# A change to a kernel

A Trainium2 kernel in raw Bass. Each change is traced through the code before it is run; then its result is given, and at the end why.

## The inputs

The reference program's inputs, by name, type and shape:

~~~text
x: float32 [4, 512, 512]
fside_BxS2xS2_0: float32 [4, 512, 512]
ctx_1024: float32 [4, 512, 256]
L0_attn_in_proj_weight: float32 [2048, 512]
L0_attn_conv1d_weight: float32 [1024, 1, 4]
L0_attn_x_proj_weight: float32 [160, 1024]
L0_attn_dt_proj_weight: float32 [1024, 128]
L0_attn_dt_proj_bias: float32 [1024]
L0_attn_A_log: float32 [1024, 16]
L0_attn_D: float32 [1024]
L0_attn_out_proj_weight: float32 [512, 1024]
L0_ffn_gate_w: float32 [16, 512]
L0_ffn_w1: float32 [16, 128, 512]
L0_ffn_w2: float32 [16, 512, 128]
L0_ffn_w3: float32 [16, 128, 512]
L0_ffn_ws_gate: float32 [512, 512]
L0_ffn_ws_up: float32 [512, 512]
L0_ffn_ws_down: float32 [512, 512]
L0_ffn_shared_gate_w: float32 [1, 512]
~~~

## The kernel

This version passes the check below. Parts that the changes do not touch are left out, as marked.

~~~python
from contextlib import ExitStack
import numpy as np
import concourse.bass as bass
from concourse import mybir
F32 = mybir.dt.float32
BF16 = mybir.dt.bfloat16
U32 = mybir.dt.uint32
ALU = mybir.AluOpType
ACT = mybir.ActivationFunctionType
AX = mybir.AxisListType
P = 128
B = 4
T = 512
D = 512
DI = 1024
NS = 16
# ... lines 17 to 21 left out
TT = T // P
KD = D // P
NBLK = DI // P
STEPS = 2
BLK_Q = NBLK // STEPS
EXP_Q = (NE + NSH) // STEPS
CN = 2
CHUNKS = NS // CN
CH_Q = BLK_Q * CHUNKS
W_RING = 4
SLOTS_E = 2
SHARED_Q = NSH // STEPS
EW = 2 * D + D
EPS_LN = 1e-5
# ... lines 36 to 41 stand in the diff
ITEMS = ([("xi", m) for m in range(8)] + [("z", 0), ("z", 1), ("bc", 0), ("dt", 0), ("z", 2), ("z", 3)]
         + [("dl", j) for j in range(8)] + [("z", m) for m in range(4, 8)])
W_ITEMS = [it for it in ITEMS if it[0] in ("xi", "z")]
W_USES = len(W_ITEMS) + NBLK
PHASES = [("g", 0), ("u", 0)]
for _i in range(1, EXP_Q):
    PHASES += [("g", _i), ("u", _i), ("d", _i - 1)]
PHASES += [("d", EXP_Q - 1)]
MLP = [("stats0", 0), ("norm0", 1), ("reduce0", 3), ("diag0", 4), ("scales0", 6), ("integers0", 8),
       ("transposed0", 10), ("h", 11), ("act", 12), ("reduce1", 13), ("diag1", 14), ("scales1", 15),
# ... lines 52 to 57 stand in the diff
def build(nc, x, w_in, conv_w, xp_w, dt_w, dt_b, a_log, d_skip, out_w, gu_w, gu_wT, dn_w, dn_wT, gate_w,
          exp_w, out):
    with ExitStack() as ctx:
        def sb(name, shape, dt=F32):
            return ctx.enter_context(nc.sbuf_tensor(name, shape, dt))
        def sem(name):
            return ctx.enter_context(nc.semaphore(name))
        bc_dram = nc.dram_tensor("bc_dram", (2 * NS, T), F32, kind="Internal").ap()
        comb_dram = nc.dram_tensor("comb_dram", (NE + 1, T), F32, kind="Internal").ap()
        ident = sb("ident", [P, P])
# ... lines 68 to 80 left out
        wst = sb("wst", [P, W_RING, 512])
        ew = sb("ew", [P, SLOTS_E, EW])
        comb_bc = sb("comb_bc", [P, SLOTS_E, T])
        x2 = sb("x2", [P, TT, D])
# ... lines 85 to 88 left out
        BB = sb("BB", [P, NS, T])
        CB = sb("CB", [P, NS, T])
        du = sb("du", [P, 1, T])
        work = sb("work", [P, 6144])
        pairs = sb("pairs", [P, 4, T])
# ... lines 94 to 103 left out
        dBu = work[:, 2048:6144].rearrange("p (s n t) -> p s n t", s=4, n=CN)
        xpad = work[:, 0:1030].rearrange("p (s t) -> p s t", s=2)
        xT = work[:, 2048:4096].rearrange("p (k t) -> p k t", k=KD)
        xn = work[:, 4096:6144].rearrange("p (k t) -> p k t", k=TT)
# ... lines 108 to 110 left out
        guwT = BB[:, 0:4, :]
        guw = CB[:, 0:4, :]
# ... lines 113 to 117 left out
        dnw = CB[:, 8:10, :].rearrange("p a (b i) -> p (a b) i", b=2)
        dnwT = CB[:, 10:12, :]
# ... lines 120 to 134 left out
        bank = [ctx.enter_context(nc.psum_tensor(f"bank{i}", [P, 512], F32)) for i in range(8)]
        acc = bank[0:4]
        accb = [t[:, :].bitcast(BF16) for t in acc]
        G, U = bank[4], bank[5]
        Y = [bank[6], bank[7]]
# ... lines 140 to 146 stand in the diff
            "ex_ready comb_ready comb_ps cT_ready comb_out init linkA linkAN linkLN linkX linkG linkO linkS linkSP sp_e_ready relu_ready sp_inv_ready sp_err_ready sum_ready").split()}
        w_in_s = [sem(f"w_in{i}") for i in range(W_RING)]
        ew_up = [sem(f"ew_up{i}") for i in range(SLOTS_E)]
        ew_down = [sem(f"ew_down{i}") for i in range(SLOTS_E)]
        bcast = [sem(f"bcast{i}") for i in range(4)]
        def wait(eng, name, value):
            s = S[name] if isinstance(name, str) else name
            if not isinstance(value, int) or value > 0:
                eng.wait_ge(s, value)
        class Chain:
            def __init__(self, eng, name, base):
                self.eng, self.sem, self.base, self.n = eng, S[name], base, 0
            def mark(self, ins):
                self.n += 1
                ins.then_inc(self.sem, 1)
            def wait(self):
                self.eng.wait_ge(self.sem, self.base + self.n)
            def __call__(self, ins):
                self.mark(ins)
                self.wait()
# ... lines 167 to 175 left out
        def _(sp):
            for dst, src in ((cw, conv_w), (dtb, dt_b), (dsk, d_skip), (A_sb, a_log), (xpw, xp_w),
                             (dtw, dt_w), (gatew, gate_w)):
                sp.dma_start(dst[:], src).then_inc(S["const_in"], 16)
            def batch_x(b):
                return x[bass.ds(b, 1), :, :].rearrange("o (t p) d -> p (o t) d", p=P)
            def weight(b, n, src):
                m = n - W_RING
                if m < 0:
                    wait(sp, "o_used", NBLK * b + m + 1)
                elif m < len(W_ITEMS):
                    sp.wait_ge(S["a_ps"], len(ITEMS) * b + ITEMS.index(W_ITEMS[m]) + 1)
# ... lines 188 to 201 stand in the diff
                        sp.wait_ge(S["bc_out"], 16 * b + 16)
                        wait(sp, "q_ready", 4 * TT * (b - 1) + 2 * TT)
                        broadcast(b, 0)
                wait(sp, "lin_ps", 2 * TT * b)
                broadcast(b, 1)
                wait(sp, "tr_done", 2 * b)
                broadcast(b, 2)
                if not isinstance(b, int):
                    comb_rows(b - 1)
                    sp.wait_ge(S["comb_out"], 16 * b)
                broadcast(b, 3)
            def broadcast(b, g):
                for half, dst in enumerate((BB, CB)):
                    rows = bc_dram[half * NS + 4 * g:half * NS + 4 * g + 4, :]
                    sp.dma_start(dst[:, 4 * g:4 * g + 4, :],
                                 rows.rearrange("n t -> (n t)").partition_broadcast(P)
                                 .rearrange("p (n t) -> p n t", n=4)).then_inc(bcast[g], 16)
            def load_e(be, jj):
                qe = STEPS * be + jj
                sp.wait_ge(S["comb_out"], 16 * be + 16)
                for i in range(EXP_Q):
                    routed = EXP_Q - SHARED_Q
                    e = jj * routed + i if i < routed else NE + jj * SHARED_Q + (i - routed)
                    src = exp_w[bass.ds(e, 1), :, :].rearrange("o p n -> p (o n)")
                    sp.wait_ge(S["u_done"], EXP_Q * qe + i + 1)
                    sp.dma_start(ew[:, i % SLOTS_E, 0:2 * D], src[:, 0:2 * D]).then_inc(ew_up[i % SLOTS_E], 16)
                    sp.wait_ge(S["down_done"], EXP_Q * qe + i + 1)
                    sp.dma_start(ew[:, i % SLOTS_E, 2 * D:3 * D], src[:, 2 * D:3 * D]).then_inc(ew_down[i % SLOTS_E], 16)
# ... lines 230 to 262 stand in the diff
            nc.gpsimd.memset(ident[:], 0.0).then_inc(S["zero_done"], 1)
            nc.gpsimd.memset(ones[:], 1.0)
            nc.gpsimd.memset(zerob[:], 0.0)
            nc.gpsimd.memset(magic[:], MAGIC)
# ... lines 267 to 269 left out
            nc.gpsimd.affine_select(out=ident[:], in_=ident[:], compare_op=ALU.not_equal, fill=1.0, base=0,
                                    pattern=[[-1, P]], channel_multiplier=1).then_inc(S["ident_done"], 1)
            pool.wait_ge(S["ident_done"], 2)
            nc.gpsimd.tensor_copy(identb[:], ident[:]).then_inc(S["const_done"], 1)
            nc.gpsimd.iota(iota[:], pattern=[[1, NE]], base=0, channel_multiplier=0,
                           allow_small_or_imprecise_dtypes=True).then_inc(S["const_done"], 1)
            def power(ready, value, dst, src, exponent, done):
                pool.wait_ge(S[ready], value)
                nc.gpsimd.tensor_tensor(dst, src, exponent, ALU.pow).then_inc(S[done], 1)
            def norm(l):
                power("var_ready", l + 1, rstd[:], mv[:, :, 1], halfpow[:, 1, :], "rstd_ready")
            def mlp_step(b, k):
                if k == "stats0":
                    norm(2 * b)
                elif k in ("reduce0", "reduce1"):
# ... lines 285 to 287 left out
                elif k == "sum":
                    norm(2 * b + 1)
            def stage_a(b, mlp):
                power("a_var_ready", b + 1, a_rstd, a_mv[:, :, 1], halfpow[:, 1, :], "a_rstd_ready")
                for n, (kind, m) in enumerate(ITEMS):
                    if kind == "dl":
                        softplus(b, m)
                    if mlp:
                        mlp_steps(mlp_step, b - 1, n, 0)
            def step(b, jj, scan, experts):
                q = STEPS * b + jj
                qe = STEPS * (b - 1) + jj
                if scan:
# ... lines 301 to 303 left out
                def chunk(c):
                    jl, s, n0 = c // CHUNKS, c % 4, CN * (c % CHUNKS)
                    if c % CHUNKS == 0:
                        dj = delta[:, bass.ds(jj * BLK_Q + jl, 1), :].rearrange("p o t -> p (o t)")
                        uj = u[:, bass.ds(jj * BLK_Q + jl, 1), :].rearrange("p o t -> p (o t)")
                        pool.wait_ge(S["dbu_ready"], ONE + CH_Q * q + c)
                        nc.gpsimd.tensor_tensor(du[:, 0, :], dj, uj, ALU.mult).then_inc(S["du_ready"], 1)
                        pool.wait_ge(S["du_ready"], BLK_Q * q + jl + 1)
                    pool.wait_ge(bcast[n0 // 4], 32 * (b + 1))
                    pool.wait_ge(S["hs_ready"], CREDIT + CH_Q * q + c - 3)
                    nc.gpsimd.tensor_tensor(
                        dBu[:, s, :, :], du[:, 0:1, :].broadcast_to([P, CN, T]),
                        BB[:, n0:n0 + CN, :], ALU.mult).then_inc(S["dbu_ready"], 1)
                def gate(i):
                    pool.wait_ge(S["t2_done"], ONE + EXP_Q * qe + i + 1)
                    pool.wait_ge(S["down_done"], EXP_Q * qe + i + 1)
# ... lines 320 to 329 stand in the diff
                nc.gpsimd.tensor_tensor(delta[:, m, :], delta[:, m, :], sp_ln[m % 2], ALU.add
                                        ).then_inc(S["sum_ready"], 1)
                pool.wait_ge(S["sum_ready"], NBLK * b + m + 1)
# ... lines 333 to 335 left out
            stage_a(0, False)
            with pool.Fori(0, STEPS) as jj:
                step(0, jj, True, False)
            with pool.Fori(1, B) as b:
                stage_a(b, True)
                with pool.Fori(0, STEPS) as jj:
                    step(b, jj, True, True)
            whole_mlp(mlp_step, B - 1)
            with pool.Fori(0, STEPS) as jj:
                step(B, jj, False, True)
        @block.scalar
# ... lines 347 to 356 stand in the diff
                    if r >= 2:
                        sc.wait_ge(S["u_ready"], NBLK * b + r - 1)
                    nc.scalar.activation(etm[:, r % 2, :], u[:, m, :], ACT.Tanh).then_inc(S["th_ready"], 1)
                for n, (kind, m) in enumerate(ITEMS):
                    sc.wait_ge(S["a_ps"], len(ITEMS) * b + n + 1)
                    ps = bank[4 + n % 4]
                    if kind == "xi":
                        if m >= 2:
                            sc.wait_ge(S["conv_done"], NBLK * b + m - 1)
# ... lines 366 to 368 left out
                    elif kind == "z":
                        if m == 0:
                            tanh_x(NBLK - 1)
                            sc.wait_ge(S["u_ready"], NBLK * b + NBLK - 1)
                        elif m == 1:
                            sc.wait_ge(S["u_ready"], NBLK * b + NBLK)
                        else:
                            sc.wait_ge(S["z_ready"], NBLK * b + m - 1)
                        nc.scalar.activation(etm[:, m % 2, :], ps[:, :], ACT.Tanh, scale=0.5
                                             ).then_inc(S["th_ready"], 1)
                    elif kind == "bc":
                        nc.scalar.copy(bcS, ps[0:2 * NS, :]).then_inc(S["bc_ready"], 1)
                    elif kind == "dt":
                        nc.scalar.copy(dtT, ps[:, :]).then_inc(S["dt_ready"], 1)
                    else:
                        s = m % 2
                        if m < 2:
                            sc.wait_ge(S["conv_done"], NBLK * (b + 1))
                        else:
                            sc.wait_ge(S["delta_ready"], NBLK * b + m - 1)
                        nc.scalar.activation(sp_e[s], ps[:, :], ACT.Abs, bias=dtb[:, m:m + 1]
                                             ).then_inc(S["linkSP"], 1)
                        sc.wait_ge(S["linkSP"], 2 * (NBLK * b + m) + 1)
                        nc.scalar.activation(sp_e[s], sp_e[s], ACT.Exp, scale=-1.0).then_inc(S["sp_e_ready"], 1)
                        sc.wait_ge(S["sp_e_ready"], NBLK * b + m + 1)
# ... lines 394 to 396 left out
                        sc.wait_ge(S["linkSP"], 2 * (NBLK * b + m) + 2)
# ... lines 398 to 401 left out
            def step(b, jj, scan, experts):
                q = STEPS * b + jj
                qe = STEPS * (b - 1) + jj
                if scan:
                    sc.wait_ge(S["delta_ready"], NBLK * (b + 1))
                def chunk(c):
                    jl, s, n0 = c // CHUNKS, c % 2, CN * (c % CHUNKS)
                    dj = delta[:, bass.ds(jj * BLK_Q + jl, 1), 1:T].rearrange("p o t -> p (o t)")
                    sc.wait_ge(S["scan_done"], 2 + CH_Q * q + c - 1)
# ... lines 411 to 413 left out
                    ins.then_inc(S["da_ready"], 1)
                def tanh_g(i):
                    sc.wait_ge(S["g_done"], EXP_Q * qe + i + 1)
                    sc.wait_ge(S["t1_done"], ONE + EXP_Q * qe + i)
                    nc.scalar.activation(etm[:, 0, :], G[:, :], ACT.Tanh, scale=0.5).then_inc(S["eth_ready"], 1)
                for p in range(CH_Q):
                    if scan:
                        chunk(p)
                    if experts and p >= 1 and p - 1 < len(PHASES) and PHASES[p - 1][0] == "g":
                        tanh_g(PHASES[p - 1][1])
            def magic_rows(b, layer, src_x, src_w):
                sc.wait_ge(S["rinv_ready"], 2 * b + layer + 1)
                for i in range(2 * TT):
                    src = (src_x if i < TT else src_w)[:, i % TT, :]
                    nc.scalar.activation(src, src, ACT.Identity, scale=rr[:, 2, i:i + 1], bias=magic[:, 0:1]
                                         ).then_inc(S["mg_ready"], 1)
            def weight_scales(b, layer):
                sc.wait_ge(S["wsc_ps"], 2 * b + layer + 1)
                nc.scalar.copy(wsc, acc[2][:, :]).then_inc(S["wsc_ready"], 1)
            def mlp_step(b, k):
                if k == "scales0":
                    magic_rows(b, 0, x1n, guw)
                elif k == "integers0":
                    weight_scales(b, 0)
                elif k == "h":
                    for t in range(TT):
                        sc.wait_ge(S["h_ready"], TT * b + t + 1)
                        nc.scalar.activation(hth[:, t, :], x1n[:, t, 0:INT], ACT.Tanh, scale=0.5
                                             ).then_inc(S["hth_ready"], 1)
                elif k == "scales1":
                    magic_rows(b, 1, act, dnw)
                elif k == "integers1":
                    weight_scales(b, 1)
                elif k == "x3":
                    sc.wait_ge(S["tr_done"], 2 * b + 2)
                    for i in range(KD):
                        nc.scalar.copy(x3T[:, i, :], acc[i][:, :]).then_inc(S["x3_ready"], 1)
                elif k == "logits":
                    sc.wait_ge(S["ex_arg"], b + 1)
                    nc.scalar.activation(pr[:, 0, :, :], pr[:, 0, :, :], ACT.Exp)
                    nc.scalar.activation(gm[:, 3, :], lg[:, :, NE], ACT.Exp, scale=-1.0).then_inc(S["ex_ready"], 1)
# ... lines 455 to 476 stand in the diff
            ve.wait_ge(S["const_in"], 16 * 7)
            V.tensor_scalar(cw[:], cw[:], 0.5, None, ALU.mult).then_inc(S["init"], 1)
            ve.wait_ge(S["a_exp"], 1)
            V.tensor_scalar(A_sb[:], A_sb[:], -1.0, None, ALU.mult).then_inc(S["init"], 1)
# ... lines 481 to 484 left out
            def norm_stats(l, src, st, mv, var_ready, link):
                for t in range(TT):
                    link.mark(V.bn_stats(st[:, t, :], src[:, t, :]))
                link.wait()
# ... lines 489 to 491 left out
                link.wait()
                V.tensor_scalar(mv[:, :, 1], mv[:, :, 1], EPS_LN, None, ALU.add).then_inc(S[var_ready], 1)
                assert link.n == LINKS["LN"], ("LN", link.n)
            def norm_apply(l, src, dst, mv, rstd, var_ready, rstd_ready, xn_ready):
                ve.wait_ge(S[rstd_ready], l + 1)
                ve.wait_ge(S[var_ready], l + 1)
# ... lines 498 to 504 stand in the diff
                norm_apply(b, xn, xn, a_mv, a_rstd, "a_var_ready", "a_rstd_ready", "a_xn_ready")
                link(V.memset(xpad[:, :, 0:TAPS - 1], 0.0))
# ... lines 507 to 512 stand in the diff
                    link(V.tensor_scalar(u[:, m, :], xp[:, 0:T], cw[:, m, 0:1], None, ALU.mult))
                    for j in range(1, TAPS):
                        ins = V.scalar_tensor_tensor(out=u[:, m, :], in0=xp[:, j:j + T], scalar=cw[:, m, j:j + 1],
                                                     in1=u[:, m, :], op0=ALU.mult, op1=ALU.add)
# ... lines 517 to 519 left out
                def silu_x(m):
                    ve.wait_ge(S["th_ready"], 2 * NBLK * b + m + 1)
                    V.scalar_tensor_tensor(out=u[:, m, :], in0=etm[:, m % 2, :], scalar=1.0, in1=u[:, m, :],
                                           op0=ALU.add, op1=ALU.mult).then_inc(S["u_ready"], 1)
                def silu_z(m, n):
                    ve.wait_ge(S["th_ready"], 2 * NBLK * b + NBLK + m + 1)
                    V.scalar_tensor_tensor(out=zg[:, m, :], in0=etm[:, m % 2, :], scalar=1.0,
                                           in1=bank[4 + n % 4][:, :], op0=ALU.add, op1=ALU.mult
                                           ).then_inc(S["z_ready"], 1)
                def softplus(m):
                    s = m % 2
                    ve.wait_ge(S["sp_e_ready"], NBLK * b + m + 1)
                    link(V.tensor_scalar(sp_err[s], sp_e[s], 1.0, -1.0, ALU.add, ALU.add))
# ... lines 533 to 535 left out
                for n, (kind, m) in enumerate(ITEMS):
# ... lines 537 to 540 left out
                    elif kind == "z":
# ... lines 542 to 544 left out
                    elif kind == "dl":
                        softplus(m)
                    if mlp:
# ... lines 548 to 550 left out
                assert link.n == LINKS["A"], ("A", link.n)
            def step(b, jj, scan, experts):
                q = STEPS * b + jj
                qe = STEPS * (b - 1) + jj
                if scan:
                    ve.wait_ge(S["linkA"], LINKS["A"] * (b + 1))
                def scan_chunk(c):
                    s = c % 4
                    ve.wait_ge(S["da_ready"], CH_Q * q + c + 1)
                    ve.wait_ge(S["dbu_ready"], ONE + CH_Q * q + c + 1)
                    state = dBu[:, s, :, :].rearrange("p n t -> p (n t)")
                    V.tensor_tensor_scan(state, dA[:, c % 2, :, :].rearrange("p n t -> p (n t)"), state,
                                         0.0, ALU.mult, ALU.add).then_inc(S["scan_done"], 1)
                def product(c):
                    s, n0 = c % 4, CN * (c % CHUNKS)
                    ve.wait_ge(S["scan_done"], 2 + CH_Q * q + c + 1)
                    ve.wait_ge(bcast[n0 // 4], 32 * (b + 1))
                    V.tensor_tensor(dBu[:, s, :, :], dBu[:, s, :, :], CB[:, n0:n0 + CN, :], ALU.mult
                                    ).then_inc(S["prod_done"], 1)
# ... lines 570 to 583 stand in the diff
                    V.scalar_tensor_tensor(out=zjl, in0=ujl, scalar=0.5, in1=zjl, op0=ALU.mult, op1=ALU.mult
                                           ).then_inc(S["y_done"], 1)
                def expert_gate(i):
                    ve.wait_ge(S["eth_ready"], EXP_Q * qe + i + 1)
                    ve.wait_ge(S["hm_ready"], ONE + EXP_Q * qe + i)
                    V.scalar_tensor_tensor(out=etm[:, 1, :], in0=etm[:, 0, :], scalar=1.0, in1=G[:, :],
                                           op0=ALU.add, op1=ALU.mult).then_inc(S["t1_done"], 1)
                def expert_up(i):
                    ve.wait_ge(S["u_done"], DOWN_CREDIT + EXP_Q * qe + i + 1)
                    ve.wait_ge(S["t1_done"], ONE + EXP_Q * qe + i + 1)
                    V.tensor_tensor(etm[:, 1, :], etm[:, 1, :], U[:, :], ALU.mult).then_inc(S["t2_done"], 1)
                for p in range(CH_Q + 1):
# ... lines 596 to 608 stand in the diff
                            expert_gate(PHASES[p - 2][1])
                        if 2 <= p < len(PHASES) + 2 and PHASES[p - 2][0] == "u":
                            expert_up(PHASES[p - 2][1])
            def finish(be):
                ve.wait_ge(S["moe_done"], be + 1)
                for t in range(TT):
                    V.tensor_tensor(x2[:, t, :], x2[:, t, :], acc[t][:, :], ALU.add).then_inc(S["fin_done"], 1)
            class Quant:
                def __init__(self, b, layer):
                    self.b, self.layer, self.r = b, layer, 2 * b + layer
                    self.x, self.w, self.wT = ((x1n, guw, guwT), (act, dnw, dnwT))[layer]
                    self.width = (D, INT)[layer]
                    self.kt = self.width // P
                def link(self, first):
                    before = sum(QUANT_LINKS[0]) if self.layer else 0
                    return Chain(ve, "linkX", sum(map(sum, QUANT_LINKS)) * self.b + before
                                 + sum(QUANT_LINKS[self.layer][:first]))
                def reduce(self):
# ... lines 627 to 638 left out
                    link.wait()
# ... lines 640 to 654 left out
                def scales(self):
                    link = self.link(2)
                    ve.wait_ge(S["sbc_ps"], self.r + 1)
                    for src, row, r0 in ((self.w, acc[0], TT), (self.x, acc[1], 0)):
                        for t in range(TT):
                            link.mark(V.tensor_tensor(src[:, t, :], src[:, t, :], row[:, 0:self.width], ALU.mult))
                        link.wait()
                        for t in range(TT):
                            link.mark(V.tensor_reduce(rr[:, 0, r0 + t:r0 + t + 1], src[:, t, :], AX.X, ALU.max,
                                                      apply_absolute_value=True))
                    link.wait()
                    link(V.tensor_scalar(rr[:, 1, :], rr[:, 0, :], EPS_Q, 1.0 / QMAX, ALU.max, ALU.mult))
                    V.reciprocal(rr[:, 2, :], rr[:, 1, :]).then_inc(S["rinv_ready"], 1)
                    for t in range(TT):
                        V.tensor_scalar(dg[:, t, :], ident[:], rr[:, 1, TT + t:TT + t + 1], None, ALU.mult
                                        ).then_inc(S["wdiag_ready"], 1)
                    assert link.n == QUANT_LINKS[self.layer][2], ("scales", link.n)
                def integers(self):
                    for i in range(2 * TT):
                        ve.wait_ge(S["mg_ready"], 2 * TT * self.r + i + 1)
                        src, o = (self.x if i < TT else self.w)[:, i % TT, :], (i % TT) * self.width
                        V.tensor_scalar(q_rows[i // TT][:, o:o + self.width], src, MAGIC, QMAX,
# ... lines 677 to 685 left out
                    ve.wait_ge(S["lin_ps"], TT * self.r + t + 1)
                    V.scalar_tensor_tensor(out=x1n[:, t, :], in0=acc[t][:, :], scalar=rr[:, 1, t:t + 1], in1=wsc,
                                           op0=ALU.mult, op1=ALU.mult).then_inc(S[ready], 1)
            def residual(b):
                ve.wait_ge(S["o_used"], NBLK * (b + 1))
                ve.wait_ge(S["x_res"], 16 * (b + 1))
                wait(ve, "out_done", 16 * b)
                for t in range(TT):
                    V.tensor_tensor(x2[:, t, :], x1n[:, t, :], acc[t][:, :], ALU.add).then_inc(S["linkO"], 1)
            def mlp_step(b, k):
                link_o = TT * 4 * b
                q = Quant(b, 1 if k.endswith("1") or k == "sum" else 0)
                if k == "stats0":
                    ve.wait_ge(S["linkO"], link_o + TT)
                    norm_stats(2 * b, x2, st, mv, "var_ready", Chain(ve, "linkLN", LINKS["LN"] * 2 * b))
                elif k in ("norm0", "norm1"):
                    norm_apply(2 * b + int(k[-1]), x2, x1n, mv, rstd, "var_ready", "rstd_ready", "xn_ready")
                elif k in ("reduce0", "reduce1"):
                    q.reduce()
                elif k in ("diag0", "diag1"):
                    q.diag()
                elif k in ("scales0", "scales1"):
                    q.scales()
                elif k in ("integers0", "integers1"):
                    q.integers()
                elif k in ("transposed0", "transposed1"):
                    q.transposed()
                elif k == "h":
# ... lines 714 to 716 left out
                elif k == "act":
                    for t in range(TT):
                        ve.wait_ge(S["hth_ready"], TT * b + t + 1)
                        V.scalar_tensor_tensor(out=act[:, t, :], in0=hth[:, t, :], scalar=1.0, in1=x1n[:, t, 0:INT],
                                               op0=ALU.add, op1=ALU.mult).then_inc(S["linkO"], 1)
# ... lines 722 to 725 left out
                elif k == "sum":
# ... lines 727 to 729 left out
                    for t in range(TT):
                        ve.wait_ge(S["linkO"], link_o + 2 * TT + t + 1)
                        V.tensor_tensor(x2[:, t, :], x2[:, t, :], x1n[:, t, :], ALU.add).then_inc(S["linkO"], 1)
# ... lines 733 to 740 left out
            def logits(b):
# ... lines 742 to 747 left out
                assert link.n == LINKS["G"][0], ("G0", link.n)
            def router(b):
                link = Chain(ve, "linkG", sum(LINKS["G"]) * b + LINKS["G"][0])
                ve.wait_ge(S["ex_ready"], b + 1)
                link(V.tensor_reduce(gm[:, 1, :], pr[:, 0, :, :], AX.X, ALU.add))
                link(V.reciprocal(gm[:, 2, :], gm[:, 1, :]))
                link.mark(V.tensor_tensor(pr[:, 0, :, :], pr[:, 0, :, :], rows(gm[:, 2, :]), ALU.mult))
                link.wait()
# ... lines 756 to 758 left out
                link.wait()
# ... lines 760 to 762 left out
                link.wait()
                link(V.tensor_copy(topf[:, 0, :, :], topi[:, :, 0:2]))
                link(V.tensor_tensor(gm[:, 4, :], top[:, :, 0], top[:, :, 1], ALU.add))
# ... lines 766 to 773 left out
                    link(V.tensor_tensor(pr[:, 1 + i, :, :], pr[:, 1 + i, :, :], rows(topf[:, 1, :, i]), ALU.mult))
                link(V.tensor_tensor(comb[:, :, 0:NE], pr[:, 1, :, :], pr[:, 2, :, :], ALU.add))
                link(V.tensor_scalar(gm[:, 3, :], gm[:, 3, :], 1.0, None, ALU.add))
# ... lines 777 to 792 stand in the diff
            finish(B - 1)
        @block.tensor
        def _(pe):
            mm = nc.tensor.matmul
            pe.wait_ge(S["const_in"], 16 * 7)
            pe.wait_ge(S["const_done"], 2)
            def norm_transposes(l, src, dst, xn_ready, done):
                for t in range(TT):
                    pe.wait_ge(S[xn_ready], TT * l + t + 1)
# ... lines 802 to 809 stand in the diff
                for kind, m in ITEMS:
                    freed.append({"xi": ("xpad_ready", NBLK * b + m + 1), "z": ("z_ready", NBLK * b + m + 1),
                                  "bc": ("bc_ready", b + 1), "dt": ("dt_ready", b + 1),
                                  "dl": ("relu_ready", NBLK * b + m + 1)}[kind])
                for n, (kind, m) in enumerate(ITEMS):
                    if mlp and n > 0:
                        mlp_steps(mlp_step, b - 1, n - 1, PE_BEHIND - 1)
                    ps = bank[4 + n % 4]
                    if n >= 4:
                        pe.wait_ge(S[freed[n - 4][0]], freed[n - 4][1])
                    if kind in ("xi", "z"):
                        pe.wait_ge(w_in_s[used % W_RING], 16 * (W_USES // W_RING * b + used // W_RING + 1))
                        for k in range(KD):
                            ins = mm(ps[:, :], wst[:, used % W_RING, k * P:(k + 1) * P], xT[:, k, :],
                                     start=(k == 0), stop=(k == KD - 1))
                        used += 1
                    elif kind == "bc":
                        pe.wait_ge(S["u_ready"], NBLK * (b + 1))
                        for k in range(NBLK):
                            ins = mm(ps[0:2 * NS, :], xpw[:, k, DTR:DTR + 2 * NS], u[:, k, :],
                                     start=(k == 0), stop=(k == NBLK - 1))
                    elif kind == "dt":
                        for k in range(NBLK):
                            ins = mm(ps[:, :], xpw[:, k, 0:DTR], u[:, k, :], start=(k == 0), stop=(k == NBLK - 1))
                    else:
                        pe.wait_ge(S["dt_ready"], b + 1)
                        ins = mm(ps[:, :], dtw[:, m * P:(m + 1) * P], dtT, start=True, stop=True)
                    ins.then_inc(S["a_ps"], 1)
                if mlp:
                    mlp_steps(mlp_step, b - 1, len(ITEMS) - 1, PE_BEHIND - 1)
                pe.wait_ge(S["z_ready"], NBLK * (b + 1))
            def step(b, jj, scan, experts):
                q = STEPS * b + jj
# ... lines 843 to 853 stand in the diff
                        pe.wait_ge(ew_up[sl], 16 * (EXP_Q // SLOTS_E * qe + i // SLOTS_E + 1))
                        pe.wait_ge(S["t1_done"], ONE + EXP_Q * qe + i)
                    if kind == "u":
                        pe.wait_ge(S["t2_done"], ONE + EXP_Q * qe + i)
                    if kind in "gu":
                        o = 0 if kind == "g" else D
                        for k in range(KD):
                            ins = mm((G if kind == "g" else U)[:, :], ew[:, sl, o + k * P:o + (k + 1) * P], x3T[:, k, :],
                                     start=(k == 0), stop=(k == KD - 1))
                        ins.then_inc(S["g_done" if kind == "g" else "u_done"], 1)
                    else:
                        pe.wait_ge(S["hm_ready"], ONE + EXP_Q * qe + i + 1)
                        pe.wait_ge(ew_down[sl], 32 * (EXP_Q // SLOTS_E * qe + i // SLOTS_E + 1))
                        for t in range(TT):
# ... lines 868 to 878 stand in the diff
                for t in range(TT):
                    mm(acc[t][:, :], zerob[:], zeros4,
                       start=True, stop=False, skip_group_check=True)
            def experts_end():
                for t in range(TT):
                    ins = mm(acc[t][:, :], zerob[:], zeros4, start=False, stop=True, skip_group_check=True)
                ins.then_inc(S["moe_done"], 1)
            zeros4 = zerob[:, 0:P].rearrange("p (o c) -> p o c", o=1).broadcast_to([P, 4, P])
            def mlp_step(b, k):
                layer = int(k[-1]) if k[-1] in "01" else 0
                r, kt = 2 * b + layer, (KD, 2)[layer]
                if k in ("norm0", "norm1"):
                    norm_transposes(2 * b + layer, x1n, acc, "xn_ready", "tr_done")
                elif k in ("diag0", "diag1"):
                    pe.wait_ge(S["diag_ready"], 2 * (KD + 2) * b + (2 * (KD + 2) if layer else 2 * KD))
                    for dst, d0 in ((acc[0], 0), (acc[1], 4)):
                        for i in range(kt):
                            ins = mm(dst[:, i * P:(i + 1) * P], ones[:], dg[:, d0 + i, :], start=True, stop=True)
                    ins.then_inc(S["sbc_ps"], 1)
                elif k in ("scales0", "scales1"):
                    pe.wait_ge(S["wdiag_ready"], TT * (r + 1))
                    for i in range(TT):
                        ins = mm(acc[2][:, i * P:(i + 1) * P], ones[:], dg[:, i, :], start=True, stop=True)
                    ins.then_inc(S["wsc_ps"], 1)
                elif k in ("integers0", "integers1"):
# ... lines 904 to 915 left out
                elif k in ("transposed0", "transposed1"):
                    pe.wait_ge(S["qT_ready"], 2 * r + 2)
                    for t in range(TT):
                        for f in range(kt):
                            ins = mm(acc[t][:, :], q_cols[0][:, f * T + t * P:f * T + (t + 1) * P],
                                     q_cols[1][:, f * T:(f + 1) * T], start=(f == 0), stop=(f == kt - 1))
                        ins.then_inc(S["lin_ps"], 1)
                elif k == "act":
                    for t in range(TT):
                        pe.wait_ge(S["a_ready"], TT * b + t + 1)
                        for f in range(INT // P):
                            ins = nc.tensor.transpose(acc[f][:, t * P:(t + 1) * P], act[:, t, f * P:(f + 1) * P],
                                                      ident[:])
                    ins.then_inc(S["xc_ps"], 1)
                elif k == "x3":
                    pe.wait_ge(S["x3_ready"], KD * (b + 1))
                    for t in range(TT):
                        for f in range(KD):
                            ins = mm(acc[0][:, t * (NE + 1):(t + 1) * (NE + 1)], x3T[:, f, t * P:(t + 1) * P],
                                     gatew[:, f, :], start=(f == 0), stop=(f == KD - 1))
                    ins.then_inc(S["lg_ps"], 1)
                elif k == "router":
                    pe.wait_ge(S["comb_ready"], b + 1)
# ... lines 939 to 965 stand in the diff
                step(B, jj, False, True)
            experts_end()
def kernel(**a):
# ... lines 969 to 985 left out
    arrays = {
# ... lines 987 to 995 left out
        "gu_w": np.stack([tiles(w) for w in gu]),
        "gu_wT": np.stack([cols(w) for w in gu]),
        "dn_w": np.stack([tiles(w) for w in dn]),
        "dn_wT": np.stack([cols(w) for w in dn]),
# ... lines 1000 to 1011 left out
~~~

## The check

Each version is built for the chip and then run in the instruction-level simulator with its race detector on. The run must end, and the outputs must be finite and agree with the reference within bounds. A version can fail by a data race, a semaphore race, a deadlock, NaN or inf, wrong values, a read of memory that it has not written, or a refusal by the build. The simulator fills memory that was never written with NaN and refuses most reads of bytes that still belong to an earlier tile.

## Change 1, to the kernel above

~~~diff
--- before.py
+++ after.py
@@ -36,6 +36,11 @@
 EPS_Q = 1e-6
 QMAX = 127.0
 MAGIC = 1.5 * 2.0 ** 23
+QUADS = CHUNKS // 2
+QUAD_Q = CH_Q // 2
+QUADS_V = 2
+QUADS_P = QUAD_Q - QUADS_V
+TWO = 2
 CREDIT = 4
 ONE = 1
 DOWN_CREDIT = SLOTS_E
@@ -52,6 +57,7 @@
        ("integers1", 16), ("transposed1", 18), ("sum", 19), ("norm1", 20), ("x3", 21), ("logits", 22),
        ("router", 24)]
 PE_BEHIND = 3
+NSUM_BEHIND = 2
 TH_ORDER = [("xi", m) for m in range(8)] + [("z", m) for m in range(8)]
 LINKS = {"A": 42, "LN": 8, "G": (2, 22)}
 QUANT_LINKS = ((4 + 4 + 2, 2, 17), (2 + 2 + 2, 2, 17))
@@ -140,7 +146,7 @@
         S = {n: sem(n) for n in (
             "const_in a_var_ready a_rstd_ready a_xn_ready a_tr_done zero_done ident_done const_done a_exp x_in x_res var_ready rstd_ready xn_ready tr_done xT_ready a_ps "
             "xpad_ready conv_done th_ready u_ready z_ready bc_ready bc_out dt_ready delta_ready "
-            "du_ready dbu_ready da_ready scan_done prod_done hs_ready nsum_done y_done "
+            "quad_ready quad_v_ready du_ready dbu_ready da_ready scan_done prod_done hs_ready nsum_done y_done "
             "g_done u_done eth_ready t1_done t2_done hm_ready down_done moe_done fin_done out_done "
             "o_used xw_in xc_ps s_arg s_pow diag_ready sbc_ps rinv_ready wdiag_ready mg_ready wsc_ps "
             "wsc_ready q_ready qT_ps qT_ready lin_ps h_ready hth_ready a_ready x3_ready lg_ps ex_arg "
@@ -188,14 +194,17 @@
                 else:
                     sp.wait_ge(S["o_used"], NBLK * b + m - len(W_ITEMS) + 1)
                 sp.dma_start(wst[:, n % W_RING, :], src).then_inc(w_in_s[n % W_RING], 16)
-            def load_a(b):
+            def load_x(b):
                 wait(sp, "hs_ready", 0 if isinstance(b, int) else CREDIT + STEPS * CH_Q * b)
                 sp.dma_start(xn, batch_x(b)).then_inc(S["x_in"], 16)
+            def load_a(b):
                 n = 0
                 for kind, m in ITEMS:
                     if kind in ("xi", "z"):
                         weight(b, n, w_in[m + (NBLK if kind == "z" else 0)])
                         n += 1
+                        if n == W_RING and not isinstance(b, int):
+                            load_mlp(b - 1)
                     if (kind, m) == ("z", 3):
                         sp.wait_ge(S["bc_ready"], 1 + b)
                         sp.dma_start(bc_dram, bcS).then_inc(S["bc_out"], 16)
@@ -230,33 +239,36 @@
                     src = comb_dram[bass.ds(e, 1), :] if i < routed else comb_dram[NE:NE + 1, :]
                     sp.dma_start(comb_bc[:, i % SLOTS_E, :], src.rearrange("o t -> (o t)").partition_broadcast(P)
                                  ).then_inc(ew_down[i % SLOTS_E], 16)
-            def load_o(b):
+            def load_res(b):
                 sp.wait_ge(S["prod_done"], STEPS * CH_Q * (b + 1))
                 sp.dma_start(x1n, batch_x(b)).then_inc(S["x_res"], 16)
-                for k in range(NBLK):
+            def load_o(b, ks):
+                for k in ks:
                     weight(b, len(W_ITEMS) + k, out_w[k])
-                for dst, src in ((guw, gu_w), (guwT, gu_wT), (dnw, dn_w), (dnwT, dn_wT)):
+            def load_mlp(b):
+                for dst, src in ((guwT, gu_wT), (guw, gu_w), (dnw, dn_w), (dnwT, dn_wT)):
                     sp.dma_start(dst, src[bass.ds(b, 1)].rearrange("o p k n -> p (o k) n")
                                  ).then_inc(S["xw_in"], 16)
-            def store(be):
-                sp.wait_ge(S["fin_done"], TT * be + TT)
-                sp.dma_start(out[bass.ds(be, 1), :, :].rearrange("o (t p) d -> p (o t) d", p=P), x2[:]
-                             ).then_inc(S["out_done"], 16)
             def comb_rows(b):
                 sp.wait_ge(S["cT_ready"], b + 1)
                 sp.dma_start(comb_dram, cT).then_inc(S["comb_out"], 16)
+            load_x(0)
             load_a(0)
-            load_o(0)
+            load_o(0, range(W_RING))
             with sp.Fori(1, B) as b:
+                load_x(b)
+                load_res(b - 1)
+                load_o(b - 1, range(W_RING, NBLK))
                 load_a(b)
+                load_o(b, range(W_RING))
                 with sp.Fori(0, STEPS) as jj:
                     load_e(b - 1, jj)
-                store(b - 1)
-                load_o(b)
+            load_res(B - 1)
+            load_mlp(B - 1)
+            load_o(B - 1, range(W_RING, NBLK))
             comb_rows(B - 1)
             with sp.Fori(0, STEPS) as jj:
                 load_e(B - 1, jj)
-            store(B - 1)
             sp.wait_ge(S["out_done"], 16 * B)
         @block.gpsimd
         def _(pool):
@@ -320,10 +332,16 @@
                     pool.wait_ge(ew_down[i % SLOTS_E], 32 * (EXP_Q // SLOTS_E * qe + i // SLOTS_E + 1))
                     nc.gpsimd.tensor_tensor(hm[:, i % 2, :], etm[:, 1, :], comb_bc[:, i % SLOTS_E, :],
                                             ALU.mult).then_inc(S["hm_ready"], 1)
+                def quad(c):
+                    pool.wait_ge(S["hs_ready"], CREDIT + CH_Q * q + c + 1)
+                    nc.gpsimd.tensor_tensor(pairs[:, c % 4 - 1, :], pairs[:, c % 4 - 1, :], pairs[:, c % 4, :],
+                                            ALU.add).then_inc(S["quad_ready"], 1)
                 for p in range(CH_Q):
                     if scan:
                         chunk(p)
-                    if experts and p - 2 >= 0 and ("u", p - 2) and p - 2 < len(PHASES) and PHASES[p - 2][0] == "u":
+                        if experts and p >= 5 and p % 2 == 1:
+                            quad(p - 4)
+                    if experts and 2 <= p < len(PHASES) + 2 and PHASES[p - 2][0] == "u":
                         gate(PHASES[p - 2][1])
             def softplus(b, m):
                 pool.wait_ge(S["sp_inv_ready"], NBLK * b + m + 1)
@@ -347,10 +365,15 @@
         def _(sc):
             sc.wait_ge(S["const_in"], 16 * 7)
             nc.scalar.activation(A_sb[:], A_sb[:], ACT.Exp).then_inc(S["a_exp"], 1)
-            def stage_a(b, mlp):
+            def head(b):
                 sc.wait_ge(S["a_tr_done"], b + 1)
                 for k in range(2):
                     nc.scalar.copy(xT[:, k, :], bank[4 + k][:, :]).then_inc(S["xT_ready"], 1)
+            def store(be):
+                sc.wait_ge(S["fin_done"], TT * be + TT)
+                sc.dma_start(out[bass.ds(be, 1), :, :].rearrange("o (t p) d -> p (o t) d", p=P), x2[:]
+                             ).then_inc(S["out_done"], 16)
+            def stage_a(b, mlp):
                 def tanh_x(m):
                     r = m
                     sc.wait_ge(S["conv_done"], NBLK * b + m + 1)
@@ -455,22 +478,26 @@
             def combine_rows(b):
                 sc.wait_ge(S["comb_ps"], b + 1)
                 nc.scalar.copy(cT, acc[1][0:NE + 1, :]).then_inc(S["cT_ready"], 1)
+            head(0)
             stage_a(0, False)
             with sc.Fori(0, STEPS) as jj:
                 step(0, jj, True, False)
             with sc.Fori(1, B) as b:
+                head(b)
                 stage_a(b, True)
                 combine_rows(b - 1)
                 with sc.Fori(0, STEPS) as jj:
                     step(b, jj, True, True)
+                store(b - 1)
             whole_mlp(mlp_step, B - 1)
             combine_rows(B - 1)
             with sc.Fori(0, STEPS) as jj:
                 step(B, jj, False, True)
+            store(B - 1)
         @block.vector
         def _(ve):
             V = nc.vector
-            for i, (free, n) in enumerate((("scan_done", 2), ("y_done", 2), ("hs_ready", CREDIT), ("nsum_done", CREDIT),
+            for i, (free, n) in enumerate((("scan_done", 2), ("y_done", 2), ("hs_ready", CREDIT), ("nsum_done", TWO),
                                            ("t1_done", ONE), ("t2_done", ONE), ("hm_ready", ONE),
                                            ("dbu_ready", ONE), ("u_done", DOWN_CREDIT), ("down_done", DOWN_CREDIT))):
                 V.memset(comb_bc[:, 0, i:i + 1], 0.0).then_inc(S[free], n)
@@ -498,7 +525,7 @@
                 for t in range(TT):
                     V.tensor_scalar(dst[:, t, :], src[:, t, :], mv[:, t, 0:1], rstd[:, t:t + 1],
                                     ALU.subtract, ALU.mult).then_inc(S[xn_ready], 1)
-            def stage_a(b, mlp):
+            def head(b):
                 link = Chain(ve, "linkA", LINKS["A"] * b)
                 ve.wait_ge(S["x_in"], 16 * (b + 1))
                 norm_stats(b, xn, a_st, a_mv, "a_var_ready", Chain(ve, "linkAN", LINKS["LN"] * b))
@@ -507,6 +534,9 @@
                 ve.wait_ge(S["a_tr_done"], b + 1)
                 for k in range(2, KD):
                     V.tensor_copy(xT[:, k, :], bank[4 + k][:, :]).then_inc(S["xT_ready"], 1)
+            def stage_a(b, mlp):
+                link = Chain(ve, "linkA", LINKS["A"] * b)
+                link.n = 1
                 def conv(m):
                     xp = xpad[:, m % 2, :]
                     ve.wait_ge(S["xpad_ready"], NBLK * b + m + 1)
@@ -570,14 +600,18 @@
                 def pair_sum(c):
                     s = c % 4
                     ve.wait_ge(S["prod_done"], CH_Q * q + c + 1)
-                    ve.wait_ge(S["nsum_done"], CREDIT + CH_Q * q + c - 3)
+                    ve.wait_ge(S["nsum_done"], TWO + QUAD_Q * q + c // 2 - 1)
                     V.tensor_tensor(pairs[:, s, :], dBu[:, s, 0, :], dBu[:, s, 1, :], ALU.add
                                     ).then_inc(S["hs_ready"], 1)
+                def quad(c):
+                    ve.wait_ge(S["hs_ready"], CREDIT + CH_Q * q + c + 1)
+                    V.tensor_tensor(pairs[:, c % 4 - 1, :], pairs[:, c % 4 - 1, :], pairs[:, c % 4, :], ALU.add
+                                    ).then_inc(S["quad_v_ready"], 1)
                 def gated(jl):
                     ujl = u[:, bass.ds(jj * BLK_Q + jl, 1), :].rearrange("p o t -> p (o t)")
                     zjl = zg[:, bass.ds(jj * BLK_Q + jl, 1), :].rearrange("p o t -> p (o t)")
                     djl = dsk[:, bass.ds(jj * BLK_Q + jl, 1)]
-                    ve.wait_ge(S["nsum_done"], CREDIT + CH_Q * q + CHUNKS * (jl + 1))
+                    ve.wait_ge(S["nsum_done"], TWO + QUAD_Q * q + QUADS * (jl + 1))
                     V.scalar_tensor_tensor(out=ujl, in0=ujl, scalar=djl, in1=Y[jl % 2][:, :], op0=ALU.mult,
                                            op1=ALU.add).then_inc(S["linkS"], 1)
                     ve.wait_ge(S["linkS"], BLK_Q * q + jl + 1)
@@ -596,13 +630,17 @@
                     if scan:
                         if p < CH_Q:
                             scan_chunk(p)
-                        if p >= 1:
+                        if p >= 1 and experts:
                             pair_sum(p - 1)
                         if p < CH_Q:
                             product(p)
+                        if experts and p == CH_Q - 1:
+                            quad(CH_Q - 3)
                         if p == CH_Q:
+                            if experts:
+                                quad(CH_Q - 1)
                             gated(BLK_Q - 1)
-                        elif p % CHUNKS == 2 and p > CHUNKS:
+                        elif p % CHUNKS == 4 and p > CHUNKS:
                             gated(p // CHUNKS - 1)
                     if experts:
                         if 2 <= p < len(PHASES) + 2 and PHASES[p - 2][0] == "g":
@@ -777,16 +815,18 @@
                 link(V.reciprocal(gm[:, 3, :], gm[:, 3, :]))
                 V.tensor_scalar(comb[:, :, NE], gm[:, 3, :], 0.5, None, ALU.mult).then_inc(S["comb_ready"], 1)
                 assert link.n == LINKS["G"][1], ("G1", link.n)
+            head(0)
             stage_a(0, False)
             with ve.Fori(0, STEPS) as jj:
                 step(0, jj, True, False)
-            residual(0)
             with ve.Fori(1, B) as b:
+                head(b)
+                residual(b - 1)
                 stage_a(b, True)
                 with ve.Fori(0, STEPS) as jj:
                     step(b, jj, True, True)
                 finish(b - 1)
-                residual(b)
+            residual(B - 1)
             whole_mlp(mlp_step, B - 1)
             with ve.Fori(0, STEPS) as jj:
                 step(B, jj, False, True)
@@ -802,8 +842,9 @@
                     for k in range(KD):
                         ins = nc.tensor.transpose(dst[k][:, t * P:(t + 1) * P], src[:, t, k * P:(k + 1) * P], ident[:])
                 ins.then_inc(S[done], 1)
+            def head(b):
+                norm_transposes(b, xn, bank[4:8], "a_xn_ready", "a_tr_done")
             def stage_a(b, mlp):
-                norm_transposes(b, xn, bank[4:8], "a_xn_ready", "a_tr_done")
                 pe.wait_ge(S["xT_ready"], KD * (b + 1))
                 used = 0
                 freed = []
@@ -843,11 +884,21 @@
                 qe = STEPS * (b - 1) + jj
                 def nsum(c):
                     jl, s = c // CHUNKS, c % 4
-                    pe.wait_ge(S["hs_ready"], CREDIT + CH_Q * q + c + 1)
-                    if c % CHUNKS == 0:
+                    first, last = c % CHUNKS == (1 if experts else 0), c % CHUNKS == CHUNKS - 1
+                    if first:
                         pe.wait_ge(S["y_done"], 2 + BLK_Q * q + jl - 1)
-                    mm(Y[jl % 2][:, :], ident[:], pairs[:, s, :], start=(c % CHUNKS == 0),
-                       stop=(c % CHUNKS == CHUNKS - 1)).then_inc(S["nsum_done"], 1)
+                    if experts:
+                        if c // 2 < QUADS_P:
+                            pe.wait_ge(S["quad_ready"], QUADS_P * (q - STEPS) + c // 2 + 1)
+                        else:
+                            pe.wait_ge(S["quad_v_ready"], QUADS_V * (q - STEPS) + c // 2 - QUADS_P + 1)
+                        mm(Y[jl % 2][:, :], ident[:], pairs[:, s - 1, :], start=first, stop=last
+                           ).then_inc(S["nsum_done"], 1)
+                    else:
+                        pe.wait_ge(S["prod_done"], CH_Q * q + c + 1)
+                        mm(Y[jl % 2][:, :], ident[:], dBu[:, s, 0, :], start=first, stop=False)
+                        mm(Y[jl % 2][:, :], ident[:], dBu[:, s, 1, :], start=False, stop=last
+                           ).then_inc(S["hs_ready"], 1)
                 def phase(kind, i):
                     sl = i % SLOTS_E
                     if kind == "g":
@@ -868,11 +919,12 @@
                             ins = mm(acc[t][:, :], hm[:, i % 2, t * P:(t + 1) * P], ew[:, sl, 2 * D:3 * D],
                                      start=False, stop=False, skip_group_check=True)
                         ins.then_inc(S["down_done"], 1)
-                for p in range(CH_Q):
+                for p in range(CH_Q + NSUM_BEHIND):
                     if experts and p < len(PHASES):
                         phase(*PHASES[p])
-                    if scan:
-                        nsum(p)
+                    c = p - NSUM_BEHIND
+                    if scan and c >= 0 and (not experts or c % 2 == 1):
+                        nsum(c)
             def experts_begin(b):
                 pe.wait_ge(S["x3_ready"], KD * b)
                 pe.wait_ge(S["cT_ready"], b)
@@ -939,27 +991,30 @@
                     for t in range(TT):
                         ins = nc.tensor.transpose(acc[1][0:NE + 1, t * P:(t + 1) * P], comb[:, t, :], ident[:])
                     ins.then_inc(S["comb_ps"], 1)
-            def mixer_out(b):
+            def mixer_out(b, ks):
                 wait(pe, "fin_done", TT * b)
                 pe.wait_ge(S["y_done"], 2 + NBLK * (b + 1))
-                for k in range(NBLK):
+                for k in ks:
                     n = len(W_ITEMS) + k
                     pe.wait_ge(w_in_s[n % W_RING], 16 * (W_USES // W_RING * b + n // W_RING + 1))
                     for t in range(TT):
                         ins = mm(acc[t][:, :], zg[:, k, t * P:(t + 1) * P], wst[:, n % W_RING, :],
                                  start=(k == 0), stop=(k == NBLK - 1))
                     ins.then_inc(S["o_used"], 1)
+            head(0)
             stage_a(0, False)
             with pe.Fori(0, STEPS) as jj:
                 step(0, jj, True, False)
-            mixer_out(0)
             with pe.Fori(1, B) as b:
+                mixer_out(b - 1, range(NBLK // 2))
+                head(b)
+                mixer_out(b - 1, range(NBLK // 2, NBLK))
                 stage_a(b, True)
                 experts_begin(b)
                 with pe.Fori(0, STEPS) as jj:
                     step(b, jj, True, True)
                 experts_end()
-                mixer_out(b)
+            mixer_out(B - 1, range(NBLK))
             whole_mlp(mlp_step, B - 1)
             experts_begin(B)
             with pe.Fori(0, STEPS) as jj:
~~~

### Trace

1. The hunks, in order.
- Constants: `QUADS`=8//2=4, `QUAD_Q`=32//2=16, `QUADS_V`=2, `QUADS_P`=14, `TWO`=2, `NSUM_BEHIND`=2 (with `CHUNKS`=16/2=8, `BLK_Q`=4, `CH_Q`=32).
- Semaphores: `quad_ready` and `quad_v_ready` added.
- SP: `load_x`, `load_res`, `load_o(b, ks)`, `load_mlp` split and moved (`xn`, `x1n`, `wst`, BB/CB aliases); `store` leaves SP.
- Pool: `quad` added on `pairs`; gate condition rewritten.
- Scalar: `head` split out of `stage_a`; `store` now issued here.
- Vector: `nsum_done` seeded with 2 instead of 4; `head` split with `link.n = 1`; `pair_sum` only with experts; `quad`; new `gated` wait and trip; `residual` moved.
- Tensor: `head` split; `nsum` has two forms, accumulating into `Y` (banks 6, 7); the loop is two trips longer; `mixer_out` is taken in halves.

2. SP start: `load_x(0)` skips its wait through `wait(..., 0)`, and `load_a(0)` skips `load_mlp` because `b` is an int. `load_o(0, range(4))` gives n=16..19, m=12..15, so `weight` waits on `a_ps` of the last four `W_ITEMS`. Tensor produces those in `stage_a(0)`. Nothing here needs the mixer first.

3. Split `head` on Vector: the chain does `link(V.memset(xpad...))`, one increment, then a new Chain starts with `link.n = 1`. The base `LINKS["A"] * b` is the same, so the next marker waits for base+2, as it would in one chain. `norm_stats` has its own chain on `linkAN`. Tensor's `head(0)` fills banks 4 to 7 before `xT_ready` can reach 4, and Scalar and Vector each evacuate two of them. The order matches on all three engines.

4. First scan, `step(0, jj, True, False)`, q=0. Does the direct read of `dBu` by Tensor race with reuse? The non-expert `nsum` waits `pe.wait_ge(S["prod_done"], CH_Q * q + c + 1)`, issues two matmuls from `dBu[:, s, 0/1, :]`, and the second carries `.then_inc(S["hs_ready"], 1)`. Pool's `chunk(c)` waits `hs_ready` ≥ 4+c-3 before writing slot c%4; for c=4 that is 5, so chunk 0's pair has been read. The Trainium skill's TensorE page says matmuls complete in program order, so the second matmul's increment covers the first. No overwrite of the slot is possible.

5. The Y accumulation in that form: `first` is c%8==0, `start=first` on the first matmul only, `stop=last` on the second at c%8==7. For jl=0 the wait is `y_done` ≥ 2+0-1=1, met by the seed of 2. The bank is opened once per block, so the group is sound.

6. Who increments `nsum_done` in this step? The only printed increments are the Vector seed `("nsum_done", TWO)` and, in `nsum`, the branch under `if experts:`, `mm(... pairs[:, s - 1, :] ...).then_inc(S["nsum_done"], 1)`. The `else` branch increments `hs_ready` alone. With experts=False chosen at trace time, the `step(0, ...)` loop emits no `nsum_done` increment for q=0 or q=1. The value stays 2.

7. Who waits on it there? `pair_sum` is skipped by `if p >= 1 and experts`. `gated` is not: it is called under `if scan:` by `elif p % CHUNKS == 4 and p > CHUNKS`. Vector at q=0 by hand: p=0 does `scan_chunk(0)` and `product(0)`; p=4 has p%8==4 but p>8 is false; p=11 scans and multiplies chunk 11; p=12 scans and multiplies chunk 12, then p%8==4 and 12>8, so `gated(0)`. Its first wait is `ve.wait_ge(S["nsum_done"], TWO + QUAD_Q * q + QUADS * (jl + 1))` = 2+0+4 = 6. The semaphore holds 2.

8. Can any engine still raise it? Tensor runs `nsum(0..12)` on `prod_done` up to 13, raising `hs_ready` to 17, then stops at `nsum(13)` waiting for `prod_done` ≥ 14, which only Vector's `product(13)` gives. Pool's `chunk(13)` to `chunk(15)` can proceed at most a few slots, then depends on `hs_ready` and, for chunk 16, on the same stalled stream. Scalar's `chunk` waits on `scan_done` and stalls too. The first `nsum_done` increment lies in `step(b≥1, ...)` on Tensor, behind the finish of `step(0, ...)` and behind `mixer_out(0, ...)`, which waits `y_done` ≥ 2+8. `y_done` comes from `gated`. The cycle is closed.

9. Could an unprinted line supply the count? The body of `nsum` is printed whole. The expected totals confirm that a count is missing: `pair_sum` at q=2 asks for 2+32+c//2-1, so 32 increments from q=0 and 1 are assumed, whereas the `quad_ready` waits subtract STEPS with `(q - STEPS)`. The `nsum_done` waits do not subtract it. Omitted lines are common to both versions, and before the change `nsum_done` was counted by `nsum` at 32 per step, so they give no ground to assume another source.

10. Remaining places, quads: Pool issues `quad(p-4)` for odd p=5..31, c=1..27, 14 of them, matching `QUADS_P`; Vector does c=29 at p=31 and c=31 at p=32, matching `QUADS_V`. At p=31 Vector has issued `pair_sum(30)`, so its wait for `hs_ready` at c=29 is covered. Pool touches only SBUF `pairs`, legal for it. Slot c%4-1 is 0 or 2 for odd c, so indices are valid.

11. Remaining places, mixer: at b=1 `load_o(0, range(4, 8))` waits `o_used` 1..4, given by the first half of `mixer_out(0)`; head then runs, and the second half uses the refilled `wst` slots. `load_mlp(b-1)` follows n==4, whose last `weight` waited for `o_used` ≥ 8b, which itself lies after every product's read of CB. `store` on Scalar waits `fin_done`, raised by Vector's `finish`, which comes after the expert step on all engines. These orders hold if they are reached.

12. Weighing: the split loads and heads look consistent. The stall at Vector p=12 of the first scan step occurs on every schedule and before any expert code. Forecast: the run will stop with Vector waiting for `nsum_done` ≥ 6 while it stays at 2, with the other engines stalled behind it: a deadlock.

Verdict before the run: it deadlocks (chance of passing: 3 in 100).

### Result

The version deadlocked.

~~~text
DeadlockException: Deadlock detected!
simulate(): machine quiescent with 14 timeline(s) still parked — deadlock:
  Core 0: DVE waits for PE, PE waits for DVE.
  The program has branches, so an instruction said to be still to come may never run.
  Core 0: DVE is stuck at I-7698 (FusedRegOps, just before kernel.py:615): nsum_done (Sem134) is 2 and must be >= 6. PE I-6682 (Matmult, kernel.py:895) would add 1, but comes 451 instructions after I-5971, where PE is stuck; 15 more instructions would add to it.
  Core 0: PE is stuck at I-5971 (Matmult, kernel.py:899): prod_done (Sem132) is 13 and must be >= 14. DVE I-3626 (TensorTensor, kernel.py:598) adds 1 on each pass of its loop, and DVE is stuck in that loop at I-7698; 63 more instructions would add to it.
  Core 0: PL is stuck at I-919 (TensorTensor, kernel.py:326): hs_ready (Sem133) is 17 and must be >= 18. PE I-5904 (Matmult, kernel.py:900) adds 1 on each pass of its loop, and PE is stuck in that loop at I-5971; 63 more instructions would add to it.
  Core 0: ACT is stuck at I-7575 (FusedRegOps, just before kernel.py:436): scan_done (Sem131) is 15 and must be >= 16. DVE I-3621 (TensorScalarPtr, kernel.py:592) adds 1 on each pass of its loop, and DVE is stuck in that loop at I-7698; 63 more instructions would add to it.
  Core 0: SP
~~~

## Trying a fix

Steps 6 to 8 found this fault. The message's DVE line, `nsum_done` 2 against 6, is step 7's `gated(0)`; `prod_done` 13 against 14 is Tensor at step 8's `nsum(13)`. Its PL and ACT lines name the same stalled stream; the SP line is cut. Step 9's unsubtracted waits need mending too.

~~~diff
--- before.py
+++ after.py
@@ -601,5 +601,5 @@
                     s = c % 4
                     ve.wait_ge(S["prod_done"], CH_Q * q + c + 1)
-                    ve.wait_ge(S["nsum_done"], TWO + QUAD_Q * q + c // 2 - 1)
+                    ve.wait_ge(S["nsum_done"], TWO + QUAD_Q * (q - STEPS) + c // 2 - 1)
                     V.tensor_tensor(pairs[:, s, :], dBu[:, s, 0, :], dBu[:, s, 1, :], ALU.add
                                     ).then_inc(S["hs_ready"], 1)
@@ -612,5 +612,8 @@
                     zjl = zg[:, bass.ds(jj * BLK_Q + jl, 1), :].rearrange("p o t -> p (o t)")
                     djl = dsk[:, bass.ds(jj * BLK_Q + jl, 1)]
-                    ve.wait_ge(S["nsum_done"], TWO + QUAD_Q * q + QUADS * (jl + 1))
+                    if experts:
+                        ve.wait_ge(S["nsum_done"], TWO + QUAD_Q * (q - STEPS) + QUADS * (jl + 1))
+                    else:
+                        ve.wait_ge(S["hs_ready"], CREDIT + CH_Q * q + CHUNKS * (jl + 1))
                     V.scalar_tensor_tensor(out=ujl, in0=ujl, scalar=djl, in1=Y[jl % 2][:, :], op0=ALU.mult,
                                            op1=ALU.add).then_inc(S["linkS"], 1)
~~~

Without experts, `gated(0)` at q=0 now asks `hs_ready` for 4+8=12, which the second matmul of chunk 7 gives, so `Y` is complete. With experts the count starts at q=2: 16 increments a step match both waits, and `pair_sum` still waits for the quad two before its own. The main risk is a second fault in the moved loads or aliased buffers, which the early stall hid. Chance of passing: 82 in 100.

The patched version passed the check.

The run confirms that the patched version ends with right values and no race; it was not run on a chip. The patch cures the fault: each wait now counts what its own form of `nsum` raises. It gives up no overlap and no part of the change. The printed lines show no other wait on `nsum_done` to mend. The two edits were not tested apart.

## Why change 1 failed

A wait must ask for no more than the increments that the build emits, and that do not themselves depend on the wait, can reach; its base must count the steps that emitted them and no others. Those steps may be of another build-time form, as with `hs_ready`, which both forms of the scan raise 32 times a step. The rule comes from the code's counts and the message. Before the change one form of `nsum` raised `nsum_done` once a chunk in every scan, so both waits held. A chip would hang too: the Trainium skill's page on debugging hangs lists unsatisfiable semaphore waits as a cause (not run).

The trace in hindsight. Steps 6 and 7 decided it: no `nsum_done` increment in the first scan, and a wait on it in `gated(0)` at p=12.

Step 8 is false in a detail, where it has Pool "for chunk 16, on the same stalled stream". Chunk 16 needs `hs_ready` ≥ 4+16-3=17, which is reached; Pool stops at chunk 17, which needs 18.

Step 9 was right that the totals miscounted: the patched version subtracts `STEPS` in both expert waits. Its remark on omitted lines was a guess that the result bears out.

Steps 10 and 11 concern code that the failing run did not reach. The patched version left that code as it was and passed, so their orders held in that run, which did not test them one by one.

To carry over. When a change gives a producer two build-time forms that increment different semaphores, list every wait on the old semaphore, evaluate it in the form that no longer raises it, and recount the base of later waits.
